# A change to a kernel

A Trainium2 kernel in raw Bass. Each change is traced through the code before it is run; then its result is given, and at the end why.

## The inputs

From the reference program:

~~~python
kernel_name = 'mk_audio_tower_d1_tok_audfeat2048_r4_d84898'
~~~

The reference program's inputs, by name, type and shape:

~~~text
x: float32 [64, 750, 1]
L0_tok_W: float32 [512, 128]
L0_tok_b: float32 [512]
L0_attn_l_q1: float32 [8]
L0_attn_l_k1: float32 [8]
L0_attn_l_q2: float32 [8]
L0_attn_l_k2: float32 [8]
L0_attn_wq: float32 [1024, 512]
L0_attn_wk: float32 [1024, 512]
L0_attn_wv: float32 [512, 512]
L0_attn_wo: float32 [512, 512]
L0_ffn_w_fc: float32 [1280, 512]
L0_ffn_w_proj: float32 [512, 1280]
~~~

## The kernel

This version passes the check below. Parts that the changes do not touch are left out, as marked.

~~~python
import math
from contextlib import ExitStack
import concourse.bass as bass
from concourse import mybir
F32 = mybir.dt.float32
F32R = mybir.dt.float32r
F16 = mybir.dt.float16
BF16 = mybir.dt.bfloat16
I32 = mybir.dt.int32
ALU = mybir.AluOpType
ACT = mybir.ActivationFunctionType
AX = mybir.AxisListType
P = 128
NB, NPATCH, STRIDE = 64, 10, 64
D, NH, DH = 512, 8, 64
HID = 1280
KD = D // P
HC = HID // P
TOK = NB * NPATCH
TT = TOK // P
GTOK = 6 * NPATCH
GP = 64
NG = -(-TOK // GTOK)
NT = -(-NG // 2)
TOKG = NG * GTOK
NPAIR = 2 * NH // 2
NHP = NH // 2
QKV = 5 * D
PIECE = 256
NPC = QKV // PIECE
FW = P + 1
FWS = 132
L_INIT = 0.8 - 0.6 * math.exp(-0.3 * 1)
LN_EPS, RMS_EPS = 1e-5, 1e-6
RMSW = 8
BATCHES = ((0, 2), (2, 4), (4, 6))
BATCH_G = 4
MASKED = -1.0e30
Z_SCALE = 2.0 ** 11
H_SCALE = 2.0 ** -2
HALF_G = (6, NG - 6)
FFN_TILES = ((0, 2), (2, TT))
QK_ORDER = [c for j in range(NPAIR) for c in (j, NPAIR + j)]
def rsqrt_guess(dve, link, y, x):
    link(dve.tensor_scalar(y, x.bitcast(I32), 1, None, ALU.logical_shift_right))
    return dve.tensor_scalar(y, y, -1.0, float(0x5F3759DF), ALU.mult, ALU.add)
def audio_block(nc, xT, w_pos, w_col, b, lam, wqkv, wo, w_fc, w_proj, out):
    with ExitStack() as ctx:
        def at(name, shape, dtype, offset):
            return nc.alloc_sbuf_tensor_at(name, shape, dtype, offset=offset)
        def sem(name):
            return ctx.enter_context(nc.semaphore(name))
        top = [(nc.sbuf_base + 31) // 32 * 32]
        def region(size):
            start = top[0]
            top[0] += (size + 31) // 32 * 32
            return start
        ones = at("ones", [P, P], F32, region(512))
        mean_w = at("mean_w", [P, P], F32, region(512))
        ident = at("ident", [P, P], F32, region(512))
# ... lines 61 to 71 left out
        lame = at("lame", [P, 2], F32, region(8))
        neglam = at("neglam", [P, 1], F32, region(4))
        bnst = at("bnst", [P, TT, 6], F32, region(120))
        stat = at("stat", [P, TT, 2], F32, region(40))
        stat2 = at("stat2", [P, TT, 2], F32, region(40))
        rtok = at("rtok", [P, TT], F32, region(20))
        rtok2 = at("rtok2", [P, TT], F32, region(20))
        rq = at("rq", [P, 2 * NT], F32, region(48))
        rq8 = at("rq8", [P, 2 * NT], F32, region(48))
        rk = at("rk", [P, NT], F32, region(24))
        nx = at("nx", [P, BATCH_G, NHP, RMSW], F32, region(512))
        nt = at("nt", [P, BATCH_G, NHP, RMSW], F32, region(512))
        ny = at("ny", [P, BATCH_G, NHP, RMSW], I32, region(512))
        linv = at("linv", [P, TT], F32, region(20))
        lshift = at("lshift", [P, TT], F32, region(20))
        lx = at("lx", [P, TT], F32, region(20))
        lt = at("lt", [P, TT], F32, region(20))
        ly = at("ly", [P, TT], I32, region(20))
# ... lines 90 to 120 left out
        mt = at("mt", [P, QKV // P, FW], F32, rm)
        wo_s = at("wo_s", [P, KD, D], F32, rm)
        rmm = region(max(8 * QKV, 4 * NHP * TOKG + 2 * HC * D))
        mh = at("mh", [P, QKV], F32R, rmm)
        ml = at("ml", [P, QKV], F32R, rmm + 4 * QKV)
# ... lines 126 to 141 left out
        bank = [ctx.enter_context(nc.psum_tensor(f"bank{i}", [P, 512], F32)) for i in range(3)]
        o_ps = ctx.enter_context(nc.psum_tensor("o_ps", [P, 2, 512], F32))
        bank += [o_ps[:, 0, :], o_ps[:, 1, :]]
        bank += [ctx.enter_context(nc.psum_tensor(f"bank{i}", [P, 512], F32)) for i in range(5, 8)]
        bank = [x[:, :] for x in bank]
        h_acc = (bank[0], bank[5], bank[7], bank[3], bank[4])
        fold_acc = (bank[1], bank[2])
        m_acc = (bank[3], bank[4])
        rb_acc = (bank[6], bank[7])
        cv_acc = bank[0]
        mean_acc = bank[6]
        ring = bank[5:8]
        s_acc = bank[0:2]
        at_acc = bank[2]
# ... lines 156 to 166 left out
        pchain = sem("pchain")
# ... lines 168 to 172 left out
        tr_mm, mh_rdy, ml_rdy = sem("tr_mm"), sem("mh_rdy"), sem("ml_rdy")
# ... lines 174 to 180 left out
        ms_rdy, msq_rdy, root_rdy, rms_rdy, on2_rdy = (sem("ms_rdy"), sem("msq_rdy"), sem("root_rdy"), sem("rms_rdy"),
                                                       sem("on2_rdy"))
# ... lines 183 to 185 left out
        lsum_rdy, lexp_rdy = sem("lsum_rdy"), sem("lexp_rdy")
        abs_rdy, ab_rdy, ab_mm = sem("abs_rdy"), sem("ab_rdy"), sem("ab_mm")
        thr_rdy = sem("thr_rdy")
# ... lines 189 to 193 left out
        vchain = sem("vchain")
        achain = sem("achain")
        uses = [("qk", 0, c) for c in QK_ORDER] + [("v", T, 0) for T in range(3)]
        n_first = len(uses)
        uses += [("qk", 1, c) for c in QK_ORDER] + [("v", T, 0) for T in range(3, NT)]
        n_uses = len(uses)
        fill = [n_first + (n_uses - n_first) * i // HALF_G[0] for i in range(HALF_G[0] + 1)]
        def is_q(u):
            return uses[u][0] == "qk" and uses[u][2] < NPAIR
        def evacuated(u):
            n = sum(is_q(w) for w in range(u + 1))
            return (q_ev, n) if is_q(u) else (kv_ev, u + 1 - n)
        def groups(half):
            return (0, HALF_G[0]) if half == 0 else (HALF_G[0], NG)
        def gps(T):
            return range(min(2, NG - 2 * T))
        def pair_of_step(n):
            return (n - 4) // 2 if n >= 4 and n % 2 == 0 else None
        def batch_groups(b):
            return range(2 * BATCHES[b][0], min(2 * BATCHES[b][1], NG))
# ... lines 214 to 216 left out
        def _(sp):
            sp.dma_start(wpos[:, :, :], w_pos).then_inc(ld_wpos, 16)
            sp.dma_start(pt[:, :], xT).then_inc(ld_x, 16)
            sp.dma_start(wcol[:, :], w_col).then_inc(ld_wcol, 16)
            sp.dma_start(wqkv_s[:, 0, :, :], wqkv[0]).then_inc(ld_qkv[0], 16)
            sp.dma_start(b_b[:, :], b.partition_broadcast(P)).then_inc(ld_b, 16)
            for f in range(1, NPC):
                sp.dma_start(wqkv_s[:, f, :, :], wqkv[f]).then_inc(ld_qkv[f], 16)
            sp.dma_start(lamt[:, :, :, :], lam.partition_broadcast(P)).then_inc(ld_lam, 16)
            sp.wait_ge(fold_mm, NPC // 2)
            sp.dma_start(fc_raw[:, :, :], w_fc).then_inc(ld_fc, 16)
            sp.wait_ge(fold_mm, NPC)
            sp.dma_start(proj_raw[:, :, :], w_proj).then_inc(ld_proj, 16)
            sp.wait_ge(q_ev, 2 * NPAIR)
            sp.wait_ge(kv_ev, n_kv)
            sp.dma_start(wo_s[:, :, :], wo).then_inc(ld_wo, 16)
            for i in range(TT):
                sp.wait_ge(o_rdy, i + 1)
                sp.dma_start(out[i], orow[i % 2][:, :]).then_inc(st_out[i % 2], 16)
            for i in range(2):
                sp.wait_ge(st_out[i], 16 * len(range(i, TT, 2)))
        @block.gpsimd
        def _(pool):
            n = [0]
            def link(ins):
                n[0] += 1
                ins.then_inc(pchain, 1)
                pool.wait_ge(pchain, n[0])
# ... lines 245 to 256 left out
            pool.wait_ge(zeros, 1)
            pool.tensor_copy(ident_b[:, :], ident[:, :]).then_inc(consts, 1)
            for half in range(2):
                s = GP * half
                pool.wait_ge(consts, 4 + half)
                pool.tensor_copy(sel[s:s + GP, :], ident[s:s + GP, s:s + GTOK]).then_inc(consts, 1)
            pool.wait_ge(consts, 6)
            link(pool.memset(mask[:, :, 0:GTOK], 0.0))
# ... lines 265 to 276 left out
            def clear_blocks(g0, g1):
                blocks = qbd[:, g0:g1, :, :, :].rearrange("p g c a q -> p (g c) (a q)")
                link(pool.memset(blocks[0:GP, :, GTOK:], 0.0))
                link(pool.memset(blocks[GP:P, :, 0:GP], 0.0))
                pool.memset(blocks[GP:P, :, GP + GTOK:], 0.0).then_inc(zeros, 1)
# ... lines 282 to 285 left out
            def combine(g):
                T, i = divmod(g, 2)
                eg, ag = e[g % 3], a[T % 2]
                if T >= 2 and i == 0:
                    pool.wait_ge(at_mm, T - 1)
                pool.wait_ge(rat_rdy, g + 1)
                link(pool.tensor_tensor(eg[:, NHP:, :], eg[:, NHP:, :],
                                        ratio[:, g % 3, :].unsqueeze(2).to_broadcast([P, NHP, GP]), ALU.mult))
                pool.tensor_tensor(ag[:, :, i, :], eg[:, NHP:, :], eg[:, 0:NHP, :], ALU.add).then_inc(a_rdy, 1)
            def rms_roots():
                pool.wait_ge(msq_rdy, 1)
                f, t = ny[:, :, :, :].bitcast(F32), nt[:, :, :, :]
                for _ in range(3):
                    link(pool.tensor_tensor(t, f, f, ALU.mult))
                    link(pool.tensor_tensor(t, t, nx[:, :, :, :], ALU.mult))
                    link(pool.tensor_scalar(t, t, -0.5, 1.5, ALU.mult, ALU.add))
                    link(pool.tensor_tensor(f, f, t, ALU.mult))
                link(pool.tensor_tensor(f, f, sinv[:, 0:BATCH_G, 0:NHP].unsqueeze(3)
                                        .to_broadcast([P, BATCH_G, NHP, RMSW]), ALU.mult))
            def normalize(T):
                n_gp = len(gps(T))
                w = on[:, T, 0:n_gp].rearrange("p g j (c d) -> p (g j c) d", d=RMSW)
                g0 = 2 * (T % 2)
                y = ny[:, g0:g0 + n_gp].bitcast(F32).rearrange("p g j c -> p (g j c)")
                pool.tensor_tensor(w, w, y.unsqueeze(2).to_broadcast([P, 32 * n_gp, RMSW]),
                                   ALU.mult).then_inc(on2_rdy, 1)
            for g in range(NG):
                combine(g)
                if g == 7:
                    rms_roots()
                    normalize(0)
                    normalize(1)
            for b in (1, 2):
                pool.wait_ge(rms_rdy, b)
                for T in range(*BATCHES[b]):
                    normalize(T)
            for k in range(2 * HC):
# ... lines 323 to 326 left out
                r_ = rel[k % 2][:, 0:n_tok]
                pool.tensor_tensor(squ[k % 2][:, 0:n_tok], r_, r_, ALU.mult).then_inc(squ_rdy, 1)
        @block.scalar
        def _(act):
            n = [0]
            def link(ins):
                n[0] += 1
                ins.then_inc(achain, 1)
                act.wait_ge(achain, n[0])
            full = (NG - 1)
            rest = TOK - full * GTOK
            act.wait_ge(ld_x, 16)
            act.activation(ph[:, 0:full, 0:GTOK], pt[:, 0:full * GTOK].rearrange("p (g q) -> p g q", q=GTOK), ACT.Copy)
            act.activation(ph[:, full, 0:rest], pt[:, full * GTOK:], ACT.Copy).then_inc(ph_rdy, 1)
            def m_hi(f):
                act.wait_ge(tr_mm, f + 1)
                act.activation(mh[:, f * PIECE:(f + 1) * PIECE], m_acc[f % 2][:, 0:PIECE], ACT.Copy).then_inc(mh_rdy, 1)
            def sign_fc(k):
                act.wait_ge(ld_fc, 16)
                link(act.activation(qfc[:, k, :], fc_raw[:, k, :], ACT.Sign))
            def abs_fc(k):
                act.activation(fc_raw[:, k, :], fc_raw[:, k, :], ACT.Abs, accum_out=part[:, 0, k:k + 1]).then_inc(abs_rdy, 1)
            def sign_abs_proj(c):
                act.wait_ge(ld_proj, 16)
                link(act.activation(qproj[:, c, :], proj_raw[:, c, :], ACT.Sign))
                act.activation(proj_raw[:, c, :], proj_raw[:, c, :], ACT.Abs,
                               accum_out=part[:, 1, c:c + 1]).then_inc(abs_rdy, 1)
            for f in range(NPC):
                act.wait_ge(fold_mm, f + 1)
                act.activation(mt[:, 2 * f:2 * f + 2, :],
                               fold_acc[f % 2][:, 0:2 * FWS].rearrange("p (c w) -> p c w", w=FWS)[:, :, 0:FW],
                               ACT.Copy).then_inc(mt_rdy, 1)
                if f >= 1:
                    m_hi(f - 1)
# ... lines 361 to 365 left out
                if f == 7:
                    act.wait_ge(lsum_rdy, 1)
                    act.activation(lame[:, :], lams[:, :], ACT.Exp).then_inc(lexp_rdy, 1)
                if f == 8:
                    sign_fc(0)
            def evacuate(u0, u1):
                for u in range(u0, u1):
                    if is_q(u):
                        _, half, c = uses[u]
                        g0, g1 = groups(half)
                        if half == 1 and c == 0:
                            act.wait_ge(zeros, 3)
                        act.wait_ge(ring_mm, u + 1)
                        for s in range(2):
                            r0 = GP * s
                            last = act.activation(
                                qbd[r0:r0 + GP, g0:g1, c, s, 0:GTOK],
                                ring[u % 3][r0:r0 + GP, 0:(g1 - g0) * GTOK].rearrange("p (g q) -> p g q", q=GTOK),
                                ACT.Identity, bias=mt[r0:r0 + GP, c, P:FW])
                        last.then_inc(q_ev, 1)
            act.wait_ge(zeros, 2)
            evacuate(0, 1)
            m_hi(NPC - 1)
            evacuate(1, 5)
            abs_fc(0)
            evacuate(5, 9)
            sign_fc(1)
            evacuate(9, 13)
            abs_fc(1)
            evacuate(13, n_first)
            def exps(g):
                act.wait_ge(d_rdy, g + 1)
                act.activation(e[g % 3][:, :, :], e[g % 3][:, :, :], ACT.Exp, scale=rq8[:, g:g + 1]).then_inc(e_rdy, 1)
            def scale_keys(T):
                act.wait_ge(at_mm, T + 1)
                if T >= 2:
                    act.wait_ge(av_mm, T - 1)
                act.activation(ats[T % 2][:, :, :, :], at_acc.rearrange("p (j h q) -> p j h q", h=2, q=GP),
                               ACT.Copy, scale=rk[:, T:T + 1]).then_inc(at_rdy, 1)
            def output(T):
                act.wait_ge(av_mm, T + 1)
                if T >= 2:
                    act.wait_ge(ms_rdy, T - 1)
                n_gp = len(gps(T))
                o_ = o_ps[:, 0:n_gp, 0:NHP * DH].rearrange("p g (j d) -> p g j d", d=DH)
                act.activation(osq[T % 2][:, 0:n_gp, :, :], o_, ACT.Square)
                act.activation(on[:, T, 0:n_gp, :, :], o_, ACT.Copy).then_inc(on_rdy, 1)
            def o_transposed(T):
                act.wait_ge(ot_mm, T + 1)
                for i in gps(T):
                    g = 2 * T + i
                    for j in range(2):
                        last = act.activation(
                            ot[:, 2 * j:2 * j + 2, g * GTOK:(g + 1) * GTOK],
                            ot_acc[:, (2 * i + j) * P:(2 * i + j + 1) * P].rearrange(
                                "p (h q) -> p h q", q=GP)[:, :, 0:GTOK], ACT.Copy)
                last.then_inc(ot_rdy, 1)
            def rms_root(b):
                m = len(batch_groups(b))
                act.wait_ge(msq_rdy, b + 1)
                act.activation(nt[:, 0:m], nx[:, 0:m], ACT.Sqrt).then_inc(root_rdy, 1)
            def z_root(n, t0, t1):
                act.wait_ge(var_rdy, n)
                act.activation(lt[:, t0:t1], lx[:, t0:t1], ACT.Sqrt).then_inc(lroot_rdy, 1)
            def z_row(i):
                act.wait_ge(shift_rdy, 1 if i < FFN_TILES[0][1] else 2)
                if i >= 3:
                    act.wait_ge(zt_mm, i - 2)
                act.activation(z[i % 3][:, :], h[:, i, :], ACT.Identity, bias=lshift[:, i:i + 1],
                               scale=linv[:, i:i + 1]).then_inc(z_rdy, 1)
            def z_hi(i):
                act.wait_ge(zt_mm, i + 1)
                act.activation(zth[:, :, i * P:(i + 1) * P], zt_acc[i % 2].rearrange("p (k t) -> p k t", t=P),
                               ACT.Copy).then_inc(zth_rdy, 1)
            def g_hi(k):
                half, c = divmod(k, HC)
                t0, t1 = FFN_TILES[half]
                act.wait_ge(squ_rdy, k + 1)
                act.activation(gh[:, c, t0 * P:t1 * P], squ[k % 2][:, 0:(t1 - t0) * P], ACT.Copy).then_inc(gh_rdy, 1)
            for g in range(NG):
                if pair_of_step(g) is not None:
                    scale_keys(pair_of_step(g))
                if g == 9:
                    o_transposed(0)
                exps(g)
                if g == 9:
                    o_transposed(1)
                if g < HALF_G[0]:
                    evacuate(fill[g], fill[g + 1])
                if pair_of_step(g) is not None:
                    output(pair_of_step(g))
                if g in (0, 2):
                    sign_fc(2 + g // 2)
                if g in (1, 3):
                    abs_fc(2 + g // 2)
                if g == HALF_G[0]:
                    act.wait_ge(ring_mm, n_uses)
                if g >= HALF_G[0]:
                    sign_abs_proj(g - HALF_G[0])
            scale_keys(4)
            output(4)
            rms_root(1)
            scale_keys(5)
            o_transposed(2)
            output(5)
            o_transposed(3)
            sign_abs_proj(5)
            rms_root(2)
            sign_abs_proj(6)
            z_root(1, 0, 2)
            sign_abs_proj(7)
            z_row(0)
            z_row(1)
            o_transposed(4)
            o_transposed(5)
            sign_abs_proj(8)
            sign_abs_proj(9)
            z_hi(0)
            z_hi(1)
            for k in range(2 * HC):
                half, c = divmod(k, HC)
                n_tok = (FFN_TILES[half][1] - FFN_TILES[half][0]) * P
                act.wait_ge(fc_mm, k + 1)
                if k >= 2:
                    act.wait_ge(squ_rdy, k - 1)
                act.activation(rel[k % 2][:, 0:n_tok], fc_acc[k % 2][:, 0:n_tok], ACT.Relu,
                               scale=H_SCALE / Z_SCALE).then_inc(rel_rdy, 1)
                if k >= 1 and k != HC:
                    g_hi(k - 1)
                if k == 2:
                    z_root(2, 2, TT)
                    z_row(2)
                if k in (4, 6):
                    z_row(k // 2 + 1)
                if k == HC - 1:
                    g_hi(k)
                    for i in range(2, TT):
                        z_hi(i)
            g_hi(2 * HC - 1)
        @block.vector
        def _(dve):
            n = [0]
            def link(ins):
                n[0] += 1
                ins.then_inc(vchain, 1)
                dve.wait_ge(vchain, n[0])
            dve.wait_ge(mean_rdy, 1)
            dve.tensor_tensor(wc[:, :, :], wpos[:, :, :], mean_acc[:, 0:FW].unsqueeze(1).to_broadcast([P, KD, FW]),
                              ALU.subtract).then_inc(wc_rdy, 1)
            dve.wait_ge(ld_b, 16)
            for i in range(TT):
                dve.wait_ge(h_mm, i + 1)
                dve.tensor_tensor(h[:, i, :], h_acc[i], b_b[:, :], ALU.add).then_inc(h_ev, 1)
            for i in range(TT):
                dve.wait_ge(h_ev, i + 1)
# ... lines 521 to 530 left out
            dve.tensor_tensor(diag[:, :, :], ident[:, :].unsqueeze(1).to_broadcast([P, TT, P]),
                              ly[:, :].bitcast(F32).unsqueeze(2).to_broadcast([P, TT, P]),
                              ALU.mult).then_inc(dg_rdy, 1)
            full = NG - 1
            rest = TOK - full * GTOK
# ... lines 536 to 538 left out
            dve.tensor_tensor(pl[:, full, 0:rest], pt[:, full * GTOK:], ph[:, full, 0:rest].bitcast(F32),
                              ALU.subtract).then_inc(pl_rdy, 1)
            dve.wait_ge(ld_lam, 16)
            link(dve.tensor_tensor(lamp[:, :, :], lamt[:, :, 0, :], lamt[:, :, 1, :], ALU.mult))
            dve.tensor_reduce(lams[:, :], lamp[:, :, :], AX.X, ALU.add).then_inc(lsum_rdy, 1)
            def m_lo(f):
                dve.wait_ge(mh_rdy, f + 1)
                dve.tensor_tensor(ml[:, f * PIECE:(f + 1) * PIECE], m_acc[f % 2][:, 0:PIECE],
                                  mh[:, f * PIECE:(f + 1) * PIECE].bitcast(F32), ALU.subtract).then_inc(ml_rdy, 1)
            for f in range(NPC - 1):
                m_lo(f)
                if f == 5:
                    dve.wait_ge(rb_rdy, 1)
                    dve.wait_ge(zeros, 1)
# ... lines 553 to 560 left out
                    last.then_inc(rk_rdy, 1)
            def evacuate(u0, u1):
                for u in range(u0, u1):
                    if is_q(u):
                        continue
                    kind, half, c = uses[u]
                    dve.wait_ge(ring_mm, u + 1)
                    if kind == "qk":
                        g0, g1 = groups(half)
                        t0, t1 = g0 * GTOK, g1 * GTOK
                        dve.scalar_tensor_tensor(kt[:, c - NPAIR, t0:t1], ring[u % 3][:, 0:t1 - t0], mt[:, c, P:FW],
                                                 r_b[:, t0:t1], ALU.add, ALU.mult).then_inc(kv_ev, 1)
                    else:
                        dve.tensor_tensor(v[:, half, :], ring[u % 3], cv_b[:, :], ALU.add).then_inc(kv_ev, 1)
            def threshold(k, total):
                dve.wait_ge(ab_mm, k + 1)
                link(dve.tensor_scalar(am[:, k:k + 1], total, 1.0 / (D * HID), 1e-5, ALU.mult, ALU.max))
                dve.tensor_scalar(thr[:, k:k + 1], am[:, k:k + 1], 0.7, None, ALU.mult).then_inc(thr_rdy, 1)
                dve.wait_ge(thr_rdy, k + 1)
            def ternary(q, w, k):
                return dve.scalar_tensor_tensor(q, w, thr[:, k:k + 1], q, ALU.is_gt, ALU.mult)
            def minus_max(g):
                s3 = s_acc[g % 2].rearrange("p (c k) -> p c k", k=GP)
                dve.wait_ge(s_mm, g + 1)
                link(dve.tensor_reduce(mx[:, g % 2, :], s3, AX.X, ALU.max))
                if g >= 3:
                    dve.wait_ge(a_rdy, g - 2)
                dve.tensor_tensor(e[g % 3][:, :, :], s3, mx[:, g % 2, :].unsqueeze(2).to_broadcast([P, NPAIR, GP]),
                                  ALU.subtract).then_inc(d_rdy, 1)
            def sums(g):
                dve.wait_ge(e_rdy, g + 1)
                link(dve.tensor_reduce(ssum[:, g % 2, :], e[g % 3][:, :, :], AX.X, ALU.add))
                link(dve.reciprocal(sinv[:, g, :], ssum[:, g % 2, :]))
                dve.scalar_tensor_tensor(ratio[:, g % 3, :], ssum[:, g % 2, 0:NHP], neglam[:, :],
                                         sinv[:, g, NHP:], ALU.mult, ALU.mult).then_inc(rat_rdy, 1)
            def sum_squares(T):
                n_gp = len(gps(T))
                dve.wait_ge(on_rdy, T + 1)
                dve.tensor_reduce(ms[:, 2 * T:2 * T + n_gp].rearrange("p g j c -> p (g j c)"),
                                  osq[T % 2][:, 0:n_gp].rearrange("p g j (c d) -> p (g j c) d", d=RMSW),
                                  AX.X, ALU.add).then_inc(ms_rdy, 1)
            def mean_squares(b):
                g0, m = batch_groups(b)[0], len(batch_groups(b))
                si = sinv[:, g0:g0 + m, 0:NHP]
                link(dve.scalar_tensor_tensor(sinv2[:, 0:m, :], si, 1.0 / RMSW / (1 - L_INIT) ** 2, si,
                                              ALU.mult, ALU.mult))
                dve.wait_ge(ms_rdy, BATCHES[b][1])
                s2 = sinv2[:, 0:m, :].rearrange("p g j -> p (g j)").unsqueeze(2).to_broadcast([P, NHP * m, RMSW])
                link(dve.tensor_tensor(nx[:, 0:m].rearrange("p g j c -> p (g j) c"),
                                       ms[:, g0:g0 + m].rearrange("p g j c -> p (g j) c"), s2, ALU.mult))
                last = dve.tensor_scalar(nx[:, 0:m], nx[:, 0:m], RMS_EPS / (1 - L_INIT) ** 2, None, ALU.add)
                if b == 0:
                    link(last)
                    last = rsqrt_guess(dve, link, ny[:, 0:m], nx[:, 0:m])
                last.then_inc(msq_rdy, 1)
            def rms_factors(b):
                g0, m = batch_groups(b)[0], len(batch_groups(b))
                dve.wait_ge(root_rdy, b)
                dve.wait_ge(on2_rdy, BATCHES[b][0])
                f = ny[:, 0:m].bitcast(F32)
                link(dve.reciprocal(f, nt[:, 0:m]))
                dve.tensor_tensor(f, f,
                                  sinv[:, g0:g0 + m, 0:NHP].unsqueeze(3).to_broadcast([P, m, NHP, RMSW]),
                                  ALU.mult).then_inc(rms_rdy, 1)
            def z_lo(i):
                dve.wait_ge(zth_rdy, i + 1)
                dve.tensor_tensor(ztl[:, :, i * P:(i + 1) * P], zt_acc[i % 2].rearrange("p (k t) -> p k t", t=P),
                                  zth[:, :, i * P:(i + 1) * P], ALU.subtract).then_inc(ztl_rdy, 1)
            def residual(i):
                dve.wait_ge(wo_mm, i + 1)
                dve.tensor_tensor(h[:, i, :], h[:, i, :], wo_acc[i % 2], ALU.add).then_inc(h1_rdy, 1)
                dve.wait_ge(h1_rdy, i + 1)
                link(dve.bn_stats(bnst[:, i, :], h[:, i, :]))
                link(dve.bn_aggr(stat2[:, i, :], bnst[:, i, :]))
            def z_vars(t0, t1):
                dve.tensor_scalar(lx[:, t0:t1], stat2[:, t0:t1, 1], LN_EPS, Z_SCALE ** -2,
                                  ALU.add, ALU.mult).then_inc(var_rdy, 1)
            def z_factors(n, t0, t1):
                dve.wait_ge(lroot_rdy, n)
                link(dve.reciprocal(linv[:, t0:t1], lt[:, t0:t1]))
                dve.scalar_tensor_tensor(lshift[:, t0:t1], stat2[:, t0:t1, 0], -1.0, linv[:, t0:t1],
                                         ALU.mult, ALU.mult).then_inc(shift_rdy, 1)
            def ternary_fc(k):
                ternary(qfc[:, k, :], fc_raw[:, k, :], 0).then_inc(qfc_rdy, 1)
            def ternary_proj(c):
                ternary(qproj[:, c, :], proj_raw[:, c, :], 1).then_inc(qproj_rdy, 1)
            m_lo(NPC - 1)
            dve.wait_ge(mt_rdy, NPC)
            dve.tensor_tensor(diag[:, 0:KD, :], ident[:, :].unsqueeze(1).to_broadcast([P, KD, P]),
                              mt[:, 2 * NPAIR:, P].unsqueeze(2).to_broadcast([P, KD, P]), ALU.mult).then_inc(dv_rdy, 1)
            dve.wait_ge(lexp_rdy, 1)
            link(dve.scalar_tensor_tensor(neglam[:, :], lame[:, 1:2], L_INIT, lame[:, 0:1], ALU.subtract, ALU.subtract))
            evacuate(0, 6)
            dve.wait_ge(cv_mm, 1)
            dve.tensor_copy(cv_b[:, :], cv_acc).then_inc(cv_rdy, 1)
            dve.wait_ge(cv_rdy, 1)
            evacuate(6, n_first)
            for g in range(NG):
                minus_max(g)
                if g < HALF_G[0]:
                    evacuate(fill[g], fill[g + 1])
                if g == 7:
                    threshold(0, abs_acc[0])
                if g >= 1:
                    sums(g - 1)
                if g >= 5 and g % 2 == 1:
                    sum_squares((g - 5) // 2)
                if g == 5:
                    dve.wait_ge(abs_rdy, KD)
                    dve.tensor_reduce(psm[:, 0:1], part[:, 0, 0:KD], AX.X, ALU.add).then_inc(ab_rdy, 1)
                if g == 7:
                    mean_squares(0)
            sums(NG - 1)
            sum_squares(3)
# ... lines 675 to 684 left out
            ternary_fc(1)
            z_factors(1, 0, 2)
            ternary_fc(2)
            residual(2)
            ternary_fc(3)
            residual(3)
            dve.wait_ge(abs_rdy, KD + HC)
            dve.tensor_reduce(psm[:, 1:2], part[:, 1, :], AX.X, ALU.add).then_inc(ab_rdy, 1)
            z_lo(0)
            residual(4)
            z_vars(2, TT)
            z_lo(1)
            threshold(1, abs_acc[1])
            def g_lo(k):
                half, c = divmod(k, HC)
                t0, t1 = FFN_TILES[half]
                dve.wait_ge(gh_rdy, k + 1)
                dve.tensor_tensor(gl[:, c, t0 * P:t1 * P], squ[k % 2][:, 0:(t1 - t0) * P], gh[:, c, t0 * P:t1 * P],
                                  ALU.subtract).then_inc(gl_rdy, 1)
            for k in range(2 * HC):
                g_lo(k)
                if k == 1:
                    z_factors(2, 2, TT)
                if k < HC:
                    ternary_proj(k)
                if k == HC - 1:
                    for i in range(2, TT):
                        z_lo(i)
            link(dve.tensor_scalar(sout[:, :], am[:, 0:1], am[:, 0:1], am[:, 1:2], ALU.mult, ALU.mult))
            link(dve.tensor_scalar(sout[:, :], sout[:, :], H_SCALE ** -2, None, ALU.mult))
            for i in range(TT):
                dve.wait_ge(pj_mm, i + 1)
                if i >= 2:
                    dve.wait_ge(st_out[i % 2], 16 * (i // 2))
                dve.scalar_tensor_tensor(orow[i % 2][:, :], pj_acc[i % 2], sout[:, :], h[:, i, :],
                                         ALU.mult, ALU.add).then_inc(o_rdy, 1)
        @block.tensor
        def _(pe):
            def mm(o, l, r, start, stop):
                return pe.matmul(o, l, r, start=start, stop=stop, skip_group_check=True)
# ... lines 725 to 729 left out
            pe.wait_ge(ld_x, 16)
            pe.wait_ge(ld_wcol, 16)
            for i in range(TT):
                mm(h_acc[i], pt[:, i * P:(i + 1) * P], wcol[:, :], True, True).then_inc(h_mm, 1)
            def transpose_piece(f):
                pe.wait_ge(mt_rdy, f + 1)
                if f >= 2:
                    pe.wait_ge(ml_rdy, f - 1)
                elif f == 0:
                    pe.wait_ge(h_ev, TT)
                for c in range(2):
                    last = pe.transpose(m_acc[f % 2][:, c * P:(c + 1) * P], mt[:, 2 * f + c, 0:P], ident[:, :])
                last.then_inc(tr_mm, 1)
            pe.wait_ge(wc_rdy, 1)
            pe.wait_ge(consts, 3)
            for f in range(NPC):
                pe.wait_ge(ld_qkv[f], 16)
                if f >= 2:
# ... lines 748 to 761 left out
            def project(u0, u1):
                for u in range(u0, u1):
                    kind, half, c = uses[u]
                    if u >= 3:
                        pe.wait_ge(*evacuated(u - 3))
                    if u < n_first:
                        pe.wait_ge(ml_rdy, c // 2 + 1 if kind == "qk" else NPC)
                    if kind == "qk":
                        g0, g1 = groups(half)
                        o = ring[u % 3][:, 0:(g1 - g0) * GTOK]
                        w = slice(c * P, (c + 1) * P)
                        mm(o, mh[:, w], ph[:, g0:g1, 0:GTOK], True, False)
                        mm(o, mh[:, w], pl[:, g0:g1, 0:GTOK], False, False)
                        last = mm(o, ml[:, w], ph[:, g0:g1, 0:GTOK], False, True)
                    else:
                        T = half
                        o = ring[u % 3]
                        xh = ph[:, 2 * T:2 * T + 2, :].rearrange("p g q -> p (g q)")
                        xl = pl[:, 2 * T:2 * T + 2, :].rearrange("p g q -> p (g q)")
                        mm(o, xh, mh[:, 4 * D:], True, False)
                        mm(o, xh, ml[:, 4 * D:], False, False)
                        last = mm(o, xl, mh[:, 4 * D:], False, True)
                    last.then_inc(ring_mm, 1)
            pe.wait_ge(zeros, 1)
            pe.wait_ge(pl_rdy, 1)
            pe.wait_ge(rb_rdy, 1)
            project(0, 1)
            transpose_piece(NPC - 1)
            project(1, 6)
            pe.wait_ge(dv_rdy, 1)
            mm(cv_acc, ones[:, :], diag[:, 0:KD, :].rearrange("p t q -> p (t q)"), True, True).then_inc(cv_mm, 1)
            project(6, n_first)
            pe.wait_ge(consts, 7)
            pe.wait_ge(cv_rdy, 1)
            def scores(g):
                if g in (0, HALF_G[0]):
                    u = (n_first if g == 0 else n_uses) - 1
                    nq = sum(is_q(w) for w in range(u + 1))
                    pe.wait_ge(q_ev, nq)
                    pe.wait_ge(kv_ev, u + 1 - nq)
                if g >= 2:
                    pe.wait_ge(d_rdy, g - 1)
                mm(s_acc[g % 2], ident_b[:, :], mask[:, :, :].rearrange("p c k -> p (c k)"), True, False)
                for c in range(NPAIR):
                    last = mm(s_acc[g % 2][:, c * GP:c * GP + GTOK],
                              qbd[:, g, c, :, :].rearrange("p h q -> p (h q)"),
                              kt[:, c, g * GTOK:(g + 1) * GTOK], False, c == NPAIR - 1)
                last.then_inc(s_mm, 1)
            def transpose_a(T):
                pe.wait_ge(a_rdy, min(2 * T + 2, NG))
                if T >= 1:
                    pe.wait_ge(at_rdy, T)
                for j in range(NHP):
                    last = pe.transpose(at_acc[:, j * P:(j + 1) * P],
                                        a[T % 2][:, j, :, :].rearrange("p g k -> p (g k)"), ident[:, :])
                last.then_inc(at_mm, 1)
            def apply(T):
                pe.wait_ge(at_rdy, T + 1)
                if T >= 1:
                    pe.wait_ge(on_rdy, T)
                for i in gps(T):
                    r0 = GP * i
                    for j in range(NHP):
                        for s in range(2):
                            last = mm(o_ps[GP * s:GP * s + GP, i, j * DH:(j + 1) * DH],
                                      ats[T % 2][r0:r0 + GTOK, j, s, :],
                                      v[r0:r0 + GTOK, T, (2 * j + s) * DH:(2 * j + s + 1) * DH], True, True)
                last.then_inc(av_mm, 1)
            def transpose_o(T):
                pe.wait_ge(on2_rdy, T + 1)
                if T >= 1:
                    pe.wait_ge(ot_rdy, T)
                for i in gps(T):
                    for j in range(2):
                        last = pe.transpose(ot_acc[:, (2 * i + j) * P:(2 * i + j + 1) * P],
                                            on[:, T, i, 2 * j:2 * j + 2, :].rearrange("p j d -> p (j d)"), ident[:, :])
                last.then_inc(ot_mm, 1)
            def transpose_z(i):
                pe.wait_ge(z_rdy, i + 1)
                if i == 1:
                    pe.wait_ge(ot_rdy, NT)
                if i >= 2:
                    pe.wait_ge(ztl_rdy, i - 1)
                for k in range(KD):
                    last = pe.transpose(zt_acc[i % 2][:, k * P:(k + 1) * P], z[i % 3][:, k * P:(k + 1) * P], ident[:, :])
                last.then_inc(zt_mm, 1)
            def project_out(i):
                t = slice(i * P, (i + 1) * P)
                pe.wait_ge(ot_rdy, min(NT, -(-(i + 1) * P // (2 * GTOK))))
                if i >= 2:
                    pe.wait_ge(h1_rdy, i - 1)
                for k in range(KD):
                    last = mm(wo_acc[i % 2], ot[:, k, t], wo_s[:, k, :], k == 0, k == KD - 1)
                last.then_inc(wo_mm, 1)
            for g in range(NG):
                if pair_of_step(g) is not None:
                    transpose_a(pair_of_step(g))
                if g == 9:
                    pe.wait_ge(thr_rdy, 1)
                    transpose_o(0)
                scores(g)
                if g < HALF_G[0]:
                    project(fill[g], fill[g + 1])
                if pair_of_step(g) is not None:
                    apply(pair_of_step(g))
                if g == 6:
                    pe.wait_ge(ab_rdy, 1)
                    pe.wait_ge(*evacuated(n_uses - 1))
                    mm(abs_acc[0], ones[:, :], psm[:, 0:1], True, True).then_inc(ab_mm, 1)
                if g == 9:
                    transpose_o(1)
            pe.wait_ge(ld_wo, 16)
            project_out(0)
            transpose_a(4)
            apply(4)
            transpose_a(5)
            transpose_o(2)
            apply(5)
            transpose_o(3)
            project_out(1)
            project_out(2)
            transpose_o(4)
            transpose_o(5)
            project_out(3)
            transpose_z(0)
            project_out(4)
            transpose_z(1)
            pe.wait_ge(ab_rdy, 2)
            mm(abs_acc[1], ones[:, :], psm[:, 1:2], True, True).then_inc(ab_mm, 1)
            pe.wait_ge(qfc_rdy, KD)
            for half in range(2):
                t0, t1 = FFN_TILES[half]
                t = slice(t0 * P, t1 * P)
                if half == 1:
                    for i in range(t0, t1):
                        transpose_z(i)
                pe.wait_ge(ztl_rdy, t1)
                for c in range(HC):
                    u = half * HC + c
                    if u >= 2:
                        pe.wait_ge(rel_rdy, u - 1)
                    for k in range(KD):
                        w = qfc[:, k, c * P:(c + 1) * P]
                        mm(fc_acc[u % 2][:, 0:(t1 - t0) * P], w, zth[:, k, t], k == 0, False)
                        last = mm(fc_acc[u % 2][:, 0:(t1 - t0) * P], w, ztl[:, k, t], False, k == KD - 1)
                    last.then_inc(fc_mm, 1)
            pe.wait_ge(qproj_rdy, HC)
            pe.wait_ge(thr_rdy, 2)
            for i in range(TT):
                t = slice(i * P, (i + 1) * P)
                pe.wait_ge(gl_rdy, HC if i < FFN_TILES[0][1] else 2 * HC)
                if i >= 2:
                    pe.wait_ge(o_rdy, i - 1)
# ... lines 915 to 918 left out
def kernel(x, L0_tok_W, L0_tok_b, L0_attn_l_q1, L0_attn_l_k1, L0_attn_l_q2, L0_attn_l_k2, L0_attn_wq, L0_attn_wk,
# ... lines 920 to 943 left out
    args = [nc.dram_tensor(n, t.shape, F32, kind="ExternalInput").ap() for n, t in arrays.items()]
    out = nc.dram_tensor("out", (TT, P, D), F32, kind="ExternalOutput").ap()
# ... lines 946 to 949 left out
~~~

## The check

Each version is built for the chip and then run in the instruction-level simulator with its race detector on. The run must end, and the outputs must be finite and agree with the reference within bounds. A version can fail by a data race, a semaphore race, a deadlock, NaN or inf, wrong values, a read of memory that it has not written, or a refusal by the build. The simulator fills memory that was never written with NaN and refuses most reads of bytes that still belong to an earlier tile.

## Change 1, to the kernel above

~~~diff
--- before.py
+++ after.py
@@ -79,8 +79,8 @@
         rq = at("rq", [P, 2 * NT], F32, region(48))
         rq8 = at("rq8", [P, 2 * NT], F32, region(48))
         rk = at("rk", [P, NT], F32, region(24))
-        nx = at("nx", [P, BATCH_G, NHP, RMSW], F32, region(512))
-        nt = at("nt", [P, BATCH_G, NHP, RMSW], F32, region(512))
+        nx = at("nx", [P, 2, BATCH_G, NHP, RMSW], F32, region(1024))
+        nt = at("nt", [P, 2, BATCH_G, NHP, RMSW], F32, region(1024))
         ny = at("ny", [P, BATCH_G, NHP, RMSW], I32, region(512))
         linv = at("linv", [P, TT], F32, region(20))
         lshift = at("lshift", [P, TT], F32, region(20))
@@ -146,7 +146,7 @@
         bank = [x[:, :] for x in bank]
         h_acc = (bank[0], bank[5], bank[7], bank[3], bank[4])
         fold_acc = (bank[1], bank[2])
-        m_acc = (bank[3], bank[4])
+        m_acc = (bank[3], bank[4], bank[0], bank[5])
         rb_acc = (bank[6], bank[7])
         cv_acc = bank[0]
         mean_acc = bank[6]
@@ -294,10 +294,10 @@
                 pool.tensor_tensor(ag[:, :, i, :], eg[:, NHP:, :], eg[:, 0:NHP, :], ALU.add).then_inc(a_rdy, 1)
             def rms_roots():
                 pool.wait_ge(msq_rdy, 1)
-                f, t = ny[:, :, :, :].bitcast(F32), nt[:, :, :, :]
+                f, t = ny[:, :, :, :].bitcast(F32), nt[:, 0]
                 for _ in range(3):
                     link(pool.tensor_tensor(t, f, f, ALU.mult))
-                    link(pool.tensor_tensor(t, t, nx[:, :, :, :], ALU.mult))
+                    link(pool.tensor_tensor(t, t, nx[:, 0], ALU.mult))
                     link(pool.tensor_scalar(t, t, -0.5, 1.5, ALU.mult, ALU.add))
                     link(pool.tensor_tensor(f, f, t, ALU.mult))
                 link(pool.tensor_tensor(f, f, sinv[:, 0:BATCH_G, 0:NHP].unsqueeze(3)
@@ -313,6 +313,7 @@
                 combine(g)
                 if g == 7:
                     rms_roots()
+                if g == 9:
                     normalize(0)
                     normalize(1)
             for b in (1, 2):
@@ -340,7 +341,7 @@
             act.activation(ph[:, full, 0:rest], pt[:, full * GTOK:], ACT.Copy).then_inc(ph_rdy, 1)
             def m_hi(f):
                 act.wait_ge(tr_mm, f + 1)
-                act.activation(mh[:, f * PIECE:(f + 1) * PIECE], m_acc[f % 2][:, 0:PIECE], ACT.Copy).then_inc(mh_rdy, 1)
+                act.activation(mh[:, f * PIECE:(f + 1) * PIECE], m_acc[f % 4][:, 0:PIECE], ACT.Copy).then_inc(mh_rdy, 1)
             def sign_fc(k):
                 act.wait_ge(ld_fc, 16)
                 link(act.activation(qfc[:, k, :], fc_raw[:, k, :], ACT.Sign))
@@ -386,13 +387,7 @@
             act.wait_ge(zeros, 2)
             evacuate(0, 1)
             m_hi(NPC - 1)
-            evacuate(1, 5)
-            abs_fc(0)
-            evacuate(5, 9)
-            sign_fc(1)
-            evacuate(9, 13)
-            abs_fc(1)
-            evacuate(13, n_first)
+            evacuate(1, n_first)
             def exps(g):
                 act.wait_ge(d_rdy, g + 1)
                 act.activation(e[g % 3][:, :, :], e[g % 3][:, :, :], ACT.Exp, scale=rq8[:, g:g + 1]).then_inc(e_rdy, 1)
@@ -423,7 +418,7 @@
             def rms_root(b):
                 m = len(batch_groups(b))
                 act.wait_ge(msq_rdy, b + 1)
-                act.activation(nt[:, 0:m], nx[:, 0:m], ACT.Sqrt).then_inc(root_rdy, 1)
+                act.activation(nt[:, 1, 0:m], nx[:, min(b, 1), 0:m], ACT.Sqrt).then_inc(root_rdy, 1)
             def z_root(n, t0, t1):
                 act.wait_ge(var_rdy, n)
                 act.activation(lt[:, t0:t1], lx[:, t0:t1], ACT.Sqrt).then_inc(lroot_rdy, 1)
@@ -445,43 +440,43 @@
             for g in range(NG):
                 if pair_of_step(g) is not None:
                     scale_keys(pair_of_step(g))
-                if g == 9:
-                    o_transposed(0)
                 exps(g)
-                if g == 9:
-                    o_transposed(1)
                 if g < HALF_G[0]:
                     evacuate(fill[g], fill[g + 1])
                 if pair_of_step(g) is not None:
                     output(pair_of_step(g))
-                if g in (0, 2):
-                    sign_fc(2 + g // 2)
-                if g in (1, 3):
-                    abs_fc(2 + g // 2)
-                if g == HALF_G[0]:
+                if g in (1, 3, 6):
+                    sign_fc({1: 1, 3: 2, 6: 3}[g])
+                if g in (0, 2, 5, 7):
+                    abs_fc({0: 0, 2: 1, 5: 2, 7: 3}[g])
+                if g == 8:
                     act.wait_ge(ring_mm, n_uses)
-                if g >= HALF_G[0]:
-                    sign_abs_proj(g - HALF_G[0])
+                if g >= 8:
+                    sign_abs_proj(g - 8)
             scale_keys(4)
+            o_transposed(0)
             output(4)
+            scale_keys(5)
             rms_root(1)
-            scale_keys(5)
+            o_transposed(1)
+            output(5)
+            sign_abs_proj(3)
             o_transposed(2)
-            output(5)
             o_transposed(3)
+            rms_root(2)
+            sign_abs_proj(4)
             sign_abs_proj(5)
-            rms_root(2)
+            z_root(1, 0, 2)
             sign_abs_proj(6)
-            z_root(1, 0, 2)
-            sign_abs_proj(7)
             z_row(0)
             z_row(1)
             o_transposed(4)
             o_transposed(5)
+            sign_abs_proj(7)
+            z_hi(0)
+            z_hi(1)
             sign_abs_proj(8)
             sign_abs_proj(9)
-            z_hi(0)
-            z_hi(1)
             for k in range(2 * HC):
                 half, c = divmod(k, HC)
                 n_tok = (FFN_TILES[half][1] - FFN_TILES[half][0]) * P
@@ -492,15 +487,14 @@
                                scale=H_SCALE / Z_SCALE).then_inc(rel_rdy, 1)
                 if k >= 1 and k != HC:
                     g_hi(k - 1)
-                if k == 2:
+                if k == 1:
                     z_root(2, 2, TT)
-                    z_row(2)
-                if k in (4, 6):
-                    z_row(k // 2 + 1)
+                if k in (2, 3, 4):
+                    z_row(k)
+                if k in (5, 7, 9):
+                    z_hi((k - 1) // 2)
                 if k == HC - 1:
                     g_hi(k)
-                    for i in range(2, TT):
-                        z_hi(i)
             g_hi(2 * HC - 1)
         @block.vector
         def _(dve):
@@ -543,7 +537,7 @@
             dve.tensor_reduce(lams[:, :], lamp[:, :, :], AX.X, ALU.add).then_inc(lsum_rdy, 1)
             def m_lo(f):
                 dve.wait_ge(mh_rdy, f + 1)
-                dve.tensor_tensor(ml[:, f * PIECE:(f + 1) * PIECE], m_acc[f % 2][:, 0:PIECE],
+                dve.tensor_tensor(ml[:, f * PIECE:(f + 1) * PIECE], m_acc[f % 4][:, 0:PIECE],
                                   mh[:, f * PIECE:(f + 1) * PIECE].bitcast(F32), ALU.subtract).then_inc(ml_rdy, 1)
             for f in range(NPC - 1):
                 m_lo(f)
@@ -606,19 +600,19 @@
                                               ALU.mult, ALU.mult))
                 dve.wait_ge(ms_rdy, BATCHES[b][1])
                 s2 = sinv2[:, 0:m, :].rearrange("p g j -> p (g j)").unsqueeze(2).to_broadcast([P, NHP * m, RMSW])
-                link(dve.tensor_tensor(nx[:, 0:m].rearrange("p g j c -> p (g j) c"),
+                link(dve.tensor_tensor(nx[:, min(b, 1), 0:m].rearrange("p g j c -> p (g j) c"),
                                        ms[:, g0:g0 + m].rearrange("p g j c -> p (g j) c"), s2, ALU.mult))
-                last = dve.tensor_scalar(nx[:, 0:m], nx[:, 0:m], RMS_EPS / (1 - L_INIT) ** 2, None, ALU.add)
+                last = dve.tensor_scalar(nx[:, min(b, 1), 0:m], nx[:, min(b, 1), 0:m], RMS_EPS / (1 - L_INIT) ** 2, None, ALU.add)
                 if b == 0:
                     link(last)
-                    last = rsqrt_guess(dve, link, ny[:, 0:m], nx[:, 0:m])
+                    last = rsqrt_guess(dve, link, ny[:, 0:m], nx[:, min(b, 1), 0:m])
                 last.then_inc(msq_rdy, 1)
             def rms_factors(b):
                 g0, m = batch_groups(b)[0], len(batch_groups(b))
                 dve.wait_ge(root_rdy, b)
                 dve.wait_ge(on2_rdy, BATCHES[b][0])
                 f = ny[:, 0:m].bitcast(F32)
-                link(dve.reciprocal(f, nt[:, 0:m]))
+                link(dve.reciprocal(f, nt[:, 1, 0:m]))
                 dve.tensor_tensor(f, f,
                                   sinv[:, g0:g0 + m, 0:NHP].unsqueeze(3).to_broadcast([P, m, NHP, RMSW]),
                                   ALU.mult).then_inc(rms_rdy, 1)
@@ -646,26 +640,27 @@
                 ternary(qproj[:, c, :], proj_raw[:, c, :], 1).then_inc(qproj_rdy, 1)
             m_lo(NPC - 1)
             dve.wait_ge(mt_rdy, NPC)
+            evacuate(0, 4)
             dve.tensor_tensor(diag[:, 0:KD, :], ident[:, :].unsqueeze(1).to_broadcast([P, KD, P]),
                               mt[:, 2 * NPAIR:, P].unsqueeze(2).to_broadcast([P, KD, P]), ALU.mult).then_inc(dv_rdy, 1)
-            dve.wait_ge(lexp_rdy, 1)
-            link(dve.scalar_tensor_tensor(neglam[:, :], lame[:, 1:2], L_INIT, lame[:, 0:1], ALU.subtract, ALU.subtract))
-            evacuate(0, 6)
+            evacuate(4, 8)
             dve.wait_ge(cv_mm, 1)
             dve.tensor_copy(cv_b[:, :], cv_acc).then_inc(cv_rdy, 1)
             dve.wait_ge(cv_rdy, 1)
-            evacuate(6, n_first)
+            evacuate(8, n_first)
+            dve.wait_ge(lexp_rdy, 1)
+            link(dve.scalar_tensor_tensor(neglam[:, :], lame[:, 1:2], L_INIT, lame[:, 0:1], ALU.subtract, ALU.subtract))
             for g in range(NG):
                 minus_max(g)
                 if g < HALF_G[0]:
                     evacuate(fill[g], fill[g + 1])
-                if g == 7:
+                if g == 10:
                     threshold(0, abs_acc[0])
                 if g >= 1:
                     sums(g - 1)
                 if g >= 5 and g % 2 == 1:
                     sum_squares((g - 5) // 2)
-                if g == 5:
+                if g == 8:
                     dve.wait_ge(abs_rdy, KD)
                     dve.tensor_reduce(psm[:, 0:1], part[:, 0, 0:KD], AX.X, ALU.add).then_inc(ab_rdy, 1)
                 if g == 7:
@@ -688,12 +683,12 @@
             residual(2)
             ternary_fc(3)
             residual(3)
+            z_lo(0)
+            z_lo(1)
+            residual(4)
+            z_vars(2, TT)
             dve.wait_ge(abs_rdy, KD + HC)
             dve.tensor_reduce(psm[:, 1:2], part[:, 1, :], AX.X, ALU.add).then_inc(ab_rdy, 1)
-            z_lo(0)
-            residual(4)
-            z_vars(2, TT)
-            z_lo(1)
             threshold(1, abs_acc[1])
             def g_lo(k):
                 half, c = divmod(k, HC)
@@ -703,13 +698,12 @@
                                   ALU.subtract).then_inc(gl_rdy, 1)
             for k in range(2 * HC):
                 g_lo(k)
-                if k == 1:
+                if k == 0:
                     z_factors(2, 2, TT)
                 if k < HC:
                     ternary_proj(k)
-                if k == HC - 1:
-                    for i in range(2, TT):
-                        z_lo(i)
+                if k in (4, 6, 8):
+                    z_lo(k // 2)
             link(dve.tensor_scalar(sout[:, :], am[:, 0:1], am[:, 0:1], am[:, 1:2], ALU.mult, ALU.mult))
             link(dve.tensor_scalar(sout[:, :], sout[:, :], H_SCALE ** -2, None, ALU.mult))
             for i in range(TT):
@@ -733,12 +727,12 @@
                 mm(h_acc[i], pt[:, i * P:(i + 1) * P], wcol[:, :], True, True).then_inc(h_mm, 1)
             def transpose_piece(f):
                 pe.wait_ge(mt_rdy, f + 1)
-                if f >= 2:
-                    pe.wait_ge(ml_rdy, f - 1)
+                if f >= 4:
+                    pe.wait_ge(ml_rdy, f - 3)
                 elif f == 0:
                     pe.wait_ge(h_ev, TT)
                 for c in range(2):
-                    last = pe.transpose(m_acc[f % 2][:, c * P:(c + 1) * P], mt[:, 2 * f + c, 0:P], ident[:, :])
+                    last = pe.transpose(m_acc[f % 4][:, c * P:(c + 1) * P], mt[:, 2 * f + c, 0:P], ident[:, :])
                 last.then_inc(tr_mm, 1)
             pe.wait_ge(wc_rdy, 1)
             pe.wait_ge(consts, 3)
@@ -785,6 +779,7 @@
             pe.wait_ge(zeros, 1)
             pe.wait_ge(pl_rdy, 1)
             pe.wait_ge(rb_rdy, 1)
+            pe.wait_ge(ml_rdy, NPC - 2)
             project(0, 1)
             transpose_piece(NPC - 1)
             project(1, 6)
@@ -856,27 +851,24 @@
             for g in range(NG):
                 if pair_of_step(g) is not None:
                     transpose_a(pair_of_step(g))
-                if g == 9:
-                    pe.wait_ge(thr_rdy, 1)
-                    transpose_o(0)
                 scores(g)
                 if g < HALF_G[0]:
                     project(fill[g], fill[g + 1])
                 if pair_of_step(g) is not None:
                     apply(pair_of_step(g))
-                if g == 6:
+                if g == 9:
                     pe.wait_ge(ab_rdy, 1)
-                    pe.wait_ge(*evacuated(n_uses - 1))
                     mm(abs_acc[0], ones[:, :], psm[:, 0:1], True, True).then_inc(ab_mm, 1)
-                if g == 9:
-                    transpose_o(1)
+            transpose_a(4)
+            pe.wait_ge(thr_rdy, 1)
+            transpose_o(0)
+            apply(4)
+            transpose_a(5)
+            transpose_o(1)
+            apply(5)
             pe.wait_ge(ld_wo, 16)
             project_out(0)
-            transpose_a(4)
-            apply(4)
-            transpose_a(5)
             transpose_o(2)
-            apply(5)
             transpose_o(3)
             project_out(1)
             project_out(2)
@@ -884,17 +876,14 @@
             transpose_o(5)
             project_out(3)
             transpose_z(0)
+            transpose_z(1)
             project_out(4)
-            transpose_z(1)
             pe.wait_ge(ab_rdy, 2)
             mm(abs_acc[1], ones[:, :], psm[:, 1:2], True, True).then_inc(ab_mm, 1)
             pe.wait_ge(qfc_rdy, KD)
             for half in range(2):
                 t0, t1 = FFN_TILES[half]
                 t = slice(t0 * P, t1 * P)
-                if half == 1:
-                    for i in range(t0, t1):
-                        transpose_z(i)
                 pe.wait_ge(ztl_rdy, t1)
                 for c in range(HC):
                     u = half * HC + c
@@ -905,6 +894,8 @@
                         mm(fc_acc[u % 2][:, 0:(t1 - t0) * P], w, zth[:, k, t], k == 0, False)
                         last = mm(fc_acc[u % 2][:, 0:(t1 - t0) * P], w, ztl[:, k, t], False, k == KD - 1)
                     last.then_inc(fc_mm, 1)
+                    if half == 0 and c in (4, 6, 8):
+                        transpose_z(c // 2)
             pe.wait_ge(qproj_rdy, HC)
             pe.wait_ge(thr_rdy, 2)
             for i in range(TT):
~~~

### Trace

1. Diff, in order.
 - `nx`, `nt` become [P,2,4,4,8], 1024 bytes each.
 - `m_acc` goes from banks 3,4 to banks 3,4,0,5.
 - Pool `rms_roots` uses plane 0, and `normalize(0)`/`(1)` move from g==7 to g==9.
 - ACT: `m_hi` uses `f % 4`, fc work moves into the group loop, `rms_root` uses plane 1, and the o_transposed/proj/z order changes.
 - DVE: `m_lo` uses `f % 4`; `mean_squares` and `rms_factors` use planes; the cv/neglam order changes; threshold 0 moves to g==10, `psm` to g==8, and `z_lo` calls move.
 - PE: `transpose_piece` distance becomes 4, `ml_rdy >= 8` is added before `project(0, 1)`, `abs_acc[0]` moves to g==9 without the evacuated wait, and output and z transposes are reordered.

2. Sizes: 2*4*4*8*4 = 1024 bytes, matching `region(1024)`. Growth is 1 KiB; the total cannot be formed. An integer index removes the plane axis, so `"p g j c -> p (g j) c"` still sees four axes.

3. Does `m_acc` clobber bank 0 or 5? Both held `h_acc`. Piece 0 waits `h_ev >= TT`, and pieces 1 to 3 follow it on PE. Piece 4 waits `ml_rdy >= 1` (`m_lo(0)`) and piece 9 waits `ml_rdy >= 6` (`m_lo(5)`, bank 4), so every reuse is held. `m_lo(f)` follows `mh_rdy >= f+1`, so the ACT read is finished as well.

4. Ring slot 0 is bank 5, last used by pieces 3 and 7. `pe.wait_ge(ml_rdy, NPC - 2)` means m_lo(0..7) are done before `project(0, 1)`. `cv_acc` is bank 0, last used by piece 6; the same wait covers it. Can that wait hang? m_lo(0..7) need only pieces 0..7, issued before the projections, so no. Fold lines 748-761 are left out.

5. DVE evacuation: TOK=640, NG=11, NT=6, n_first=19, n_uses=38. `evacuate(0, 4)` handles u=1,3, before `dv_rdy`. PE's `project(1, 6)` needs evacuations only up to u=2, so it reaches the `dv_rdy` wait without a cycle. `project(6, ...)` at u=8 needs u=5, handled by `evacuate(4, 8)`, which itself needs only ring_mm 8. The v uses 16..18 read `cv_b` after `cv_rdy`. `neglam` is linked before the first `sums`.

6. fc signs before in-place Abs: sign 0 at f==8, abs 0 at g=0; sign/abs 1 at g=1/2; 2 at 3/5; 3 at 6/7. Each sign is linked, hence finished. `abs_rdy` reaches 4 at g=7 and proj begins at g=8, so DVE's wait for 4 at g=8 covers exactly the fc parts. `qproj` starts after `ring_mm >= 38`.

7. Removed `evacuated(37)` wait before `abs_acc[0]`: is its bank still being read? `scores(6)` already waits `q_ev` and `kv_ev` for u=37, earlier on PE, which closes it. Timing: PE g=9 needs `ab_rdy` 1 from DVE g=8, which needs s_mm 9 and ACT g=7. DVE `threshold(0)` at g=10 needs s_mm 11 through `minus_max(10)`, and ab_mm 1. No cycle. PE waits `thr_rdy` before `transpose_o(0)`.

8. Planes: Pool's roots read `nx[:, 0]` and write `nt[:, 0]`, while batches 1 and 2 use plane 1, so delaying Pool does not expose those buffers. `ny` is still shared. `rms_factors(1)` waits `on2_rdy >= 2`, incremented by `normalize(0)` and `(1)`, now after `combine(9)`. Those need `rat_rdy` 10 from DVE g=10, so Pool arrives. Reuse of plane 1 between batches 1 and 2 rests partly on DVE lines 675-684, left out and not altered by the diff.

9. Tail of attention. PE: transpose_a(4), transpose_o(0), apply(4), transpose_a(5), transpose_o(1), apply(5), project_out(0). ACT: scale_keys(4), o_transposed(0), output(4), scale_keys(5), rms_root(1), o_transposed(1). apply(4) needs at_rdy 5; output(4) needs av_mm 5 and ms_rdy 3, supplied at DVE g=9; transpose_a(5) needs at_rdy 5; scale_keys(5) needs at_mm 6; apply(5) needs on_rdy 5 and at_rdy 6. All come earlier. `project_out(0)` needs ot_rdy 2, thus o_transposed(1) after `rms_root(1)`, which needs msq_rdy 2. A hidden `residual(0)` ahead of `mean_squares(1)` would form a cycle; those lines are left out, and nothing printed shows that order.

10. Later tail: transpose_o(2) needs on2 3; project_out(1), (2), (3) need ot_rdy 3, 5-group counts included: ceil(256/120)=3, ceil(384/120)=4, ceil(512/120)=5. ACT supplies 3 and 4 before `rms_root(2)`, then 5 and 6 after z_row(0), (1). transpose_z(1) before project_out(4) waits ot_rdy 6; ACT's o_transposed(5) needs only transpose_o(5), already issued. z_lo(0), (1) need z_hi(0), (1), independent of residual(4).

11. Does ztl_rdy 2 no longer imply residual(4) before fc matmuls reuse PSUM? True, z_lo(1) moved ahead of it. PE also waits `ab_rdy >= 2`, whose increment now comes after residual(4) on DVE. Closed.

12. FFN interleave. DVE k=0 z_factors(2) needs ACT's z_root at k=1, and g_lo(0) needs g_hi(0) at ACT k=1; z_row(2) follows at k=2. PE transpose_z(2) after c=4 needs z_rdy 3 and ztl_rdy 1. ACT k=5 z_hi(2) needs zt_mm 3. DVE k=4 z_lo(2) needs zth_rdy 3, after g_hi(4) in ACT k=5, whose squ(4) is upstream of that z_lo. transpose_z(3) after c=6 needs ztl 2. transpose_z(4) after c=8 needs ztl 3 from DVE k=4. z_lo(4) at k=8 needs ACT k=9's z_hi(4), placed before g_hi(9). Every link points backward.

13. Could `zt_acc` share a bank with `fc_acc`? The definitions are left out. The old code put transpose_z(2) right after the half-0 matmuls with no wait for the final Relu reads, so sharing there would already have raced. z_hi(2..4) write columns 256 and up of `zth`, while half 0 reads 0..255. z[i%3] reuse for i=3,4 keeps `zt_mm` i-2.

14. Forecast: no printed line gives a failure. The riskiest new access is ring slot 0 and `cv_acc` over the new `m_acc` banks, closed by `pe.wait_ge(ml_rdy, NPC - 2)`. Remaining doubt lies in the hidden DVE order and bank aliases. A pass is expected.

Verdict before the run: it passes the check (chance of passing: 82 in 100).

### Result

The version passed the check.

## Why change 1 passed

A near version failed with a data race:

~~~text
RaceCondition: Single-core race (core 0)
WRITE(nx_73) without proper synchronization with prior op READ(nx_73) which is Pool instruction #58, but this WRITE is only synchronized with Pool instructions through #48.
Prior Instruction I-282 :  PL TensorTensor wait:S[pchain]>=27 out=[dt.float32@nt_74_set:[[128, 128], [1, 128]]] in=[dt.float32@nt_74_set:[[128, 128], [1, 128]], dt.float32@nx_73_set:[[128, 128], [1, 128]]] op=AluOpType.mult  update:S[pchain]++1
[cut]
~~~

From that version to this one (the hunks that bear on the fault; 2 others are left out):

~~~diff
--- before.py
+++ after.py
@@ -80,6 +80,6 @@
         rq8 = at("rq8", [P, 2 * NT], F32, region(48))
         rk = at("rk", [P, NT], F32, region(24))
-        nx = at("nx", [P, BATCH_G, NHP, RMSW], F32, region(512))
-        nt = at("nt", [P, BATCH_G, NHP, RMSW], F32, region(512))
+        nx = at("nx", [P, 2, BATCH_G, NHP, RMSW], F32, region(1024))
+        nt = at("nt", [P, 2, BATCH_G, NHP, RMSW], F32, region(1024))
         ny = at("ny", [P, BATCH_G, NHP, RMSW], I32, region(512))
         linv = at("linv", [P, TT], F32, region(20))
@@ -295,8 +295,8 @@
             def rms_roots():
                 pool.wait_ge(msq_rdy, 1)
-                f, t = ny[:, :, :, :].bitcast(F32), nt[:, :, :, :]
+                f, t = ny[:, :, :, :].bitcast(F32), nt[:, 0]
                 for _ in range(3):
                     link(pool.tensor_tensor(t, f, f, ALU.mult))
-                    link(pool.tensor_tensor(t, t, nx[:, :, :, :], ALU.mult))
+                    link(pool.tensor_tensor(t, t, nx[:, 0], ALU.mult))
                     link(pool.tensor_scalar(t, t, -0.5, 1.5, ALU.mult, ALU.add))
                     link(pool.tensor_tensor(f, f, t, ALU.mult))
@@ -601,10 +601,10 @@
                 dve.wait_ge(ms_rdy, BATCHES[b][1])
                 s2 = sinv2[:, 0:m, :].rearrange("p g j -> p (g j)").unsqueeze(2).to_broadcast([P, NHP * m, RMSW])
-                link(dve.tensor_tensor(nx[:, 0:m].rearrange("p g j c -> p (g j) c"),
+                link(dve.tensor_tensor(nx[:, min(b, 1), 0:m].rearrange("p g j c -> p (g j) c"),
                                        ms[:, g0:g0 + m].rearrange("p g j c -> p (g j) c"), s2, ALU.mult))
-                last = dve.tensor_scalar(nx[:, 0:m], nx[:, 0:m], RMS_EPS / (1 - L_INIT) ** 2, None, ALU.add)
+                last = dve.tensor_scalar(nx[:, min(b, 1), 0:m], nx[:, min(b, 1), 0:m], RMS_EPS / (1 - L_INIT) ** 2, None, ALU.add)
                 if b == 0:
                     link(last)
-                    last = rsqrt_guess(dve, link, ny[:, 0:m], nx[:, 0:m])
+                    last = rsqrt_guess(dve, link, ny[:, 0:m], nx[:, min(b, 1), 0:m])
                 last.then_inc(msq_rdy, 1)
             def rms_factors(b):
~~~

The place most exposed is `nx`. Pool's `rms_roots` reads batch 0 from it, and DVE's `mean_squares(1)` later writes batch 1.

In the kernel before the change, PE ran `transpose_o(0)` ahead of `scores(9)`. It waited `pe.wait_ge(on2_rdy, T + 1)`, raised by `normalize(0)` after the linked roots. `minus_max(9)` then waited for `s_mm` 10, so later DVE writes came after Pool's reads.

The change moves `transpose_o(0)` behind the loop. The DVE wait on Pool printed in the group loop is `dve.wait_ge(a_rdy, g - 2)`, at most 8, which is `combine(7)`, issued before the roots. `ms_rdy` 4 also leads back only to `a_rdy` 8.

The second plane keeps the code right: Pool reads `nx[:, 0]`, while `mean_squares` writes `nx[:, min(b, 1), 0:m]`, plane 1 for batches 1 and 2.

The near version had a single plane. Its message names a Pool read of `nx_73`, #58, with the write ordered only through #48. The write is likely that of `mean_squares(1)`; its instruction is cut off and its call stands in left-out lines. The deciding rule, that a write needs a synchronisation reaching every earlier read of the same bytes on another engine, comes from the message.

On a chip. No chip run of this version is shown, and a pass in the simulator leaves that open.

The trace in hindsight. Step 8 decided it: batches 1 and 2 use plane 1, apart from Pool's plane 0. It reached the protection but not the lost order: moving `transpose_o(0)` behind the loop removed DVE's path to the end of `rms_roots`. Step 14 named the `m_acc` banks as riskiest instead; the near version failed on `nx`.

Step 4's "need only pieces 0..7" is too narrow: `m_lo(6)` and `m_lo(7)` also stand behind DVE's `dve.wait_ge(rb_rdy, 1)` and `dve.wait_ge(zeros, 1)`, which PE waits for as well just before, so no hang follows. Steps 4, 8, 9 and 13 rested partly on left-out lines. The pass settles, for the simulator, the hidden DVE order doubted in steps 8 and 9, the left-out fold lines of step 4 and the bank aliases of step 13.

To carry over. When a wait-bearing call such as `transpose_o(0)` moves later, list the buffers whose reuse on another engine was ordered through it, and check that each has another wait or its own plane.
